# A change to a kernel

A Trainium2 kernel in raw Bass. Each change is traced through the code before it is run; then its result is given, and at the end why.

## The inputs

From the reference program:

~~~python
kernel_name = 'mk_vit_tower_d2_tok_img1024_r4_e45bf7'
~~~

The reference program's inputs, by name, type and shape:

~~~text
x: float32 [32, 3, 96, 96]
L0_tok_W_lin: float32 [256, 768]
L0_tok_b_lin: float32 [256]
L0_tok_class_token: float32 [1, 1, 256]
L0_tok_position_embeddings: float32 [1, 37, 256]
L0_attn_wq: float32 [16, 64, 256]
L0_attn_wk: float32 [16, 64, 256]
L0_attn_wv: float32 [16, 64, 256]
L0_attn_wo: float32 [256, 1024]
L0_ffn_w1: float32 [256, 1024]
L0_ffn_b1: float32 [1024]
L0_ffn_w2: float32 [1024, 256]
L0_ffn_b2: float32 [256]
L1_attn_Wq: float32 [256, 1024]
L1_attn_Wk: float32 [256, 1024]
L1_attn_Wv: float32 [256, 1024]
L1_attn_Wo: float32 [1024, 256]
L1_attn_bo: float32 [256]
L1_ffn_gate_weight: float32 [8, 256]
L1_ffn_w1: float32 [8, 1024, 256]
L1_ffn_b1: float32 [8, 1024]
L1_ffn_w2: float32 [8, 256, 1024]
L1_ffn_b2: float32 [8, 256]
~~~

## The kernel

This version passes the check below. Parts that the changes do not touch are left out, as marked.

~~~python
from contextlib import ExitStack
import concourse.bass as bass
from concourse import mybir
F32 = mybir.dt.float32
F32R = mybir.dt.float32r
BF16 = mybir.dt.bfloat16
I32 = mybir.dt.int32
ALU = mybir.AluOpType
ACT = mybir.ActivationFunctionType
AX_X = mybir.AxisListType.X
P = 128
B, C, IMG, PATCH = 32, 3, 96, 16
SIDE = IMG // PATCH
TOK = SIDE * SIDE + 1
D = 256
KD = D // P
KF = C * PATCH * PATCH // P
HEADS, DH = 16, 64
HD = HEADS * DH
KO = HD // P
FF = 1024
KH = FF // P
E = 8
TOPK = 4 * 256 * 6
NLOG = B * TOK * E
GI = 3
GW = GI * TOK + 1
NG = -(-B // GI)
NTOK = [min(GI, B - g * GI) * TOK for g in range(NG)]
T = (NG - 1) * GW + NTOK[-1]
GC = 3
CW = GC * GW
NC = -(-NG // GC)
CHUNKS = [(c * CW, min(CW, T - c * CW)) for c in range(NC)]
GROUPS = [list(range(c * GC, min((c + 1) * GC, NG))) for c in range(NC)]
QH = 4
NQ = HEADS // QH
QUADS = [(c, g, t) for c in range(NC) for g in GROUPS[c] for t in range(NQ)]
EPS = 1e-5
UNIT = 256.0
MAGIC = 1.5 * 2.0 ** 23
KNOT = 64.0
MAGIC_KNOT = MAGIC * KNOT
# ... lines 44 to 51 left out
S_B2M = S_B1M + E * KH
S_GATE = S_B2M + KD * E
S_END = S_GATE + KD * E
PIECE = KD * 1024
WSLOTS = 4
def vit_tower(nc, x, w_lin, weights, small, ident_in, mask_in, out):
    with ExitStack() as ctx:
        def sb(name, shape, dt=F32):
            return ctx.enter_context(nc.sbuf_tensor(name, shape, dt))
        def sem(name):
            return ctx.enter_context(nc.semaphore(name))
        h = sb("h", [P, KD, T])
        xn = sb("xn", [P, 2, KD, T], F32R)
        wslot = sb("wslot", [P, WSLOTS, 2, PIECE], F32R)
        raw = sb("raw", [P, 2, PIECE])
        hid = sb("hid", [P, 2, 2, KH * CW], F32R)
        work = sb("work", [P, HEADS, CW])
        vbuf = sb("vbuf", [P, 2, HD])
        probs = sb("probs", [P, 3, QH * GW])
        probsT = sb("probsT", [P, 2, QH * GW])
        xc = sb("xc", [P, 2, KD, CW])
        sq = sb("sq", [P, KD, CW])
        rs = sb("rs", [P, CW])
        rt = sb("rt", [P, CW])
        prm = sb("prm", [P, S_END])
# ... lines 77 to 79 left out
        gateR = sb("gateR", [P, 2, KD * E], F32R)
        ident = sb("ident", [P, P])
        identb = sb("identb", [P, P], BF16)
        maskf = sb("maskf", [P, 2, GW])
# ... lines 84 to 91 stand in the diff
        rsum = sb("rsum", [P, 4 * QH])
        logits = sb("logits", [P, NG * E])
        keys = sb("keys", [P, NG * E])
# ... lines 95 to 100 left out
        found = sb("found", [P, 1], I32)
        tryb = sb("tryb", [P, 1], I32)
        newb = sb("newb", [P, 1], I32)
        bank = {n: ctx.enter_context(nc.psum_tensor(n, [P, 512], F32))
                for n in ("D0", "D1", "S0", "S1", "T0", "T1", "O0", "O1")}
        BD = [bank["D0"], bank["D1"]]
        BS = [bank["S0"], bank["S1"]]
        BT = [bank["T0"], bank["T1"]]
        BO = [bank["O0"], bank["O1"]]
        BH = BD + BS
        small_in = sem("small_in")
        mats_in = sem("mats_in")
# ... lines 113 to 119 stand in the diff
        pool_line = sem("pool_line")
        consts = sem("consts")
        params = sem("params")
        masks = sem("masks")
        emb_mm = sem("emb_mm")
        h_set = sem("h_set")
        pads = sem("pads")
        ln_mean = [sem(f"ln_mean{n}") for n in range(4)]
        ln_xc = [sem(f"ln_xc{n}") for n in range(4)]
        ln_sq = [sem(f"ln_sq{n}") for n in range(4)]
        ln_var = [sem(f"ln_var{n}") for n in range(4)]
        ln_ln = [sem(f"ln_ln{n}") for n in range(4)]
        ln_rs = [sem(f"ln_rs{n}") for n in range(4)]
# ... lines 133 to 139 stand in the diff
        s_mm = [sem(f"s_mm{n}") for n in range(2)]
# ... lines 141 to 149 left out
        h_attn = [sem(f"h_attn{n}") for n in range(2)]
        ff1_mm = sem("ff1_mm")
        ff_t = sem("ff_t")
# ... lines 153 to 155 left out
        ff_knot = sem("ff_knot")
        ff_y0 = sem("ff_y0")
        ff_y1 = sem("ff_y1")
# ... lines 159 to 164 stand in the diff
        ff2_mm = sem("ff2_mm")
        ff2_ev = sem("ff2_ev")
        h_ff = sem("h_ff")
        log_mm = sem("log_mm")
# ... lines 169 to 172 left out
        gb_act = sem("gb_act")
# ... lines 174 to 177 left out
        m2_mm = sem("m2_mm")
        m_y = sem("m_y")
        h_moe = sem("h_moe")
        stored = sem("stored")
        FIRST_W = 1 + NC
        NSTART = FIRST_W + 2
        NPIECE = FIRST_W + len(weights)
        def piece_split(i):
            return (start_split, i + 1) if i < NSTART else (pool_split, i - NSTART + 1)
# ... lines 187 to 195 left out
        def place_free(i):
            if i < FIRST_W:
                return (emb_mm, KD * (i - 2)) if i >= 3 else None
            j = i - FIRST_W
            if j < WSLOTS - 1:
                return None
            return [(emb_mm, KD * NC),
                    (qk_mm[0], 16 * (NC - 1) + 8), (qk_mm[0], 16 * NC), (v_mm[0], 2 * NG), (out_mm[0], KD * NC),
                    (ff1_mm, KH * NC), (ff2_mm, KD * NC),
                    (qk_mm[1], 16 * (NC - 1) + 8), (qk_mm[1], 16 * NC), (v_mm[1], 2 * NG), (out_mm[1], KD * NC),
                    ][j - 3] if j < 14 else ((m1_mm, m2_mm)[j % 2], (KH, KD)[j % 2] * NC * ((j - 14) // 2 + 1))
        W_QKVO = [0, 6]
        W_FF, W_MOE = 4, 10
# ... lines 209 to 214 left out
        def cols(g):
            return slice(g * GW, g * GW + NTOK[g])
        def ff_bufs(s):
            w = CHUNKS[s // KH][1]
            return [work[:, 5 * (s % 3) + k, 0:w] for k in range(5)]
        def ff_pool_diff(pool, s):
# ... lines 221 to 226 stand in the diff
            nc.gpsimd.tensor_tensor(y0, y0, v, ALU.add).then_inc(ff_sum, 1)
        def moe_add(pool, e, c, dc):
            a, w = CHUNKS[c]
            j = (e * NC + c) * KD + dc
            pool.wait_ge(m_y, j + 1)
            if j >= KD * NC:
# ... lines 233 to 238 stand in the diff
            return work[:, 4 + j % 4, :]
        def moe_gate(e, c):
            return work[:, 8 + (e % 2) * NC + c, :]
        def heads_out(k, c, t, a, nt):
            m = QH * (t // 2)
# ... lines 244 to 249 stand in the diff
            sp.dma_start(prm[:, :], small).then_inc(small_in, 16)
            for i in range(NPIECE):
                if i >= 2:
                    sp.wait_ge(*piece_split(i - 2))
# ... lines 254 to 272 left out
        @block.gpsimd
# ... lines 274 to 326 stand in the diff
                        pe.wait_ge(h_set, KD * (c - 1) + dc + 1)
                    wl = [wslot[:, WSLOTS - 1, k, 0:KF * D].rearrange("p (a n) -> p a n", n=D) for k in range(2)]
                    split_products(pe, BD[dc][:, 0:w],
# ... lines 330 to 358 stand in the diff
                    a, w = CHUNKS[c]
                    pe.wait_ge(ln_out[n], c + 1)
                    for m in range(2 * KO):
                        j = 2 * KO * c + m
# ... lines 363 to 383 stand in the diff
                                       lambda i: normed(i, cols(g)),
                                       lambda i: [weight(v_w, k, HD)[:, i, half * 512:(half + 1) * 512]
                                                  for k in range(2)], KD, v_mm[l])
                def scores(q):
# ... lines 388 to 395 stand in the diff
                    pe.matmul(bank4, identb[0:nt, 0:nt], maskb[0:nt, l, :, 0:nt], start=True, stop=False,
                              skip_group_check=True)
                    r = DH * (t % 2)
                    for i, hd in enumerate(heads(t)):
                        mm = pe.matmul(BS[q % 2][0:nt, i * GW:i * GW + nt],
                                       work[r:r + DH, hd // 2, a:a + nt], work[r:r + DH, KO + hd // 2, a:a + nt],
                                       start=False, stop=(i == QH - 1), skip_group_check=True)
                    mm.then_inc(s_mm[l], 1)
                def transposes(q):
# ... lines 405 to 410 stand in the diff
                        mm = pe.transpose(BT[q % 2][0:nt, i * GW:i * GW + nt],
                                          probs[0:nt, q % 3, i * GW:i * GW + nt], ident[0:nt, 0:nt])
                    mm.then_inc(t_mm[l], 1)
# ... lines 414 to 439 left out
                for c in range(NC):
                    project_qk(c)
                    mine = [q for q in range(len(QUADS)) if QUADS[q][0] == c]
                    for q in mine + [mine[-1] + 1, mine[-1] + 2, mine[-1] + 3]:
# ... lines 444 to 448 left out
                            transposes(q - 2)
# ... lines 450 to 459 stand in the diff
                if c == 0:
                    wait_weight(pe, W_FF)
                for m in range(KH):
                    s = KH * c + m
                    if s >= 4:
                        pe.wait_ge(ff_t, s - 3)
# ... lines 466 to 471 stand in the diff
                if c == 0:
                    wait_weight(pe, W_FF + 1)
                for dc in range(KD):
                    if c >= 1:
                        pe.wait_ge(ff2_ev, KD * (c - 1) + dc + 1)
# ... lines 477 to 497 stand in the diff
                          stop=True).then_inc(cnt_mm, 1)
            def moe_up(e, c):
                a, w = CHUNKS[c]
                if c == 0:
                    wait_weight(pe, W_MOE + 2 * e)
                for m in range(KH):
                    s = (e * NC + c) * KH + m
                    if s >= 4:
                        pe.wait_ge(m_gelu, s - 3)
# ... lines 507 to 515 stand in the diff
                    if j >= 2:
                        pe.wait_ge(gb_act, j - 1)
# ... lines 518 to 524 left out
            def moe_down(e, c):
# ... lines 526 to 530 left out
                for dc in range(KD):
                    if j >= 1:
                        pe.wait_ge(m_y, KD * (j - 1) + dc + 1)
# ... lines 534 to 544 stand in the diff
                    spread_gates(e)
                if n >= 1:
                    moe_down(*steps[n - 1])
            moe_down(*steps[-1])
        @block.scalar
        def _(act):
            done = [0]
            def link(ins):
                done[0] += 1
                ins.then_inc(act_line, 1)
                act.wait_ge(act_line, done[0])
            def high_part(i):
                act.wait_ge(raw_in[i % 2], 16 * (i // 2 + 1))
                if place_free(i):
                    act.wait_ge(*place_free(i))
                nc.scalar.activation(piece_place(i)[0], raw[:, i % 2, 0:piece_size(i)],
                                     ACT.Copy).then_inc(high_ready, 1)
            for i in range(FIRST_W):
# ... lines 563 to 592 stand in the diff
                        act.wait_ge(o_mm[l], NQ * (g - 1))
                    nc.scalar.activation(vbuf[0:NTOK[g], g % 2, 0:512], BD[0][0:NTOK[g], :],
                                         ACT.Copy).then_inc(v_act[l], 1)
# ... lines 596 to 607 left out
                def high_out(pair):
# ... lines 609 to 613 left out
                    nc.scalar.activation(heads_out(0, c, t, a, nt), out_pair(pair, nt),
# ... lines 615 to 620 stand in the diff
                            move_v(QUADS[q][1])
                        if q in mine:
# ... lines 623 to 633 stand in the diff
                if s >= 3:
                    act.wait_ge(ff_sum, s - 2)
                nc.scalar.activation(v, BH[s % 4][:, 0:CHUNKS[s // KH][1]], ACT.Identity,
                                     bias=b1u[:, s % KH:s % KH + 1], scale=UNIT).then_inc(ff_t, 1)
            def ff_shape(s):
# ... lines 639 to 644 left out
                nc.scalar.activation(v, v, ACT.Relu, scale=0.25).then_inc(ff_relu, 1)
# ... lines 646 to 663 stand in the diff
                    act.wait_ge(gb_mm, j + 1)
                    if e >= 2:
                        act.wait_ge(m_y, KD * ((e - 2) * NC + c + 1))
                    nc.scalar.activation(moe_gate(e, c)[:, 0:w], BT[j % 2][:, 0:w], ACT.Copy).then_inc(gb_act, 1)
            for s in range(E * NC * KH):
# ... lines 669 to 679 stand in the diff
            done = [0]
# ... lines 681 to 684 left out
            def link(ins):
                dve.wait_ge(dve_line, tick(ins))
# ... lines 687 to 705 left out
            def set_h(c):
                for dc in range(KD):
                    dve.wait_ge(emb_mm, KD * c + dc + 1)
                    for g in GROUPS[c]:
                        ni = NTOK[g] // TOK
                        a = g * GW - CHUNKS[c][0]
                        ins = nc.vector.tensor_tensor(
                            h[:, dc, cols(g)].rearrange("p (i n) -> p i n", n=TOK),
# ... lines 714 to 719 stand in the diff
            for c in range(NC):
# ... lines 721 to 726 stand in the diff
                for i in range(QH):
                    ins = nc.vector.tensor_copy(maskb[:, l, i, :], maskf[:, l, :])
            ins.then_inc(masks, 1)
# ... lines 730 to 766 stand in the diff
                        dve.wait_ge(o_mm[l], NQ * (g - 1))
                    nc.vector.tensor_copy(vbuf[0:NTOK[g], g % 2, 512:HD], BD[1][0:NTOK[g], :]).then_inc(v_dve[l], 1)
# ... lines 769 to 803 left out
                def add_out(c):
                    a, w = CHUNKS[c]
                    for dc in range(KD):
                        dve.wait_ge(out_mm[l], KD * c + dc + 1)
                        if l == 0:
                            ins = nc.vector.tensor_tensor(h[:, dc, a:a + w], BD[dc][:, 0:w], h[:, dc, a:a + w],
                                                          ALU.add)
                        else:
                            ins = nc.vector.scalar_tensor_tensor(
                                h[:, dc, a:a + w], BD[dc][:, 0:w], prm[:, S_BO + dc:S_BO + dc + 1],
# ... lines 814 to 820 stand in the diff
# ... lines 821 to 827 left out
# ... lines 828 to 838 stand in the diff
                dve.wait_ge(ff_t, s + 1)
                nc.vector.tensor_scalar(v, v, MAGIC, MAGIC, ALU.add, ALU.subtract).then_inc(ff_v, 1)
# ... lines 841 to 855 stand in the diff
                v, a, kn, y0, y1 = ff_bufs(s)
                c, m = s // KH, s % KH
                w = CHUNKS[c][1]
# ... lines 859 to 866 left out
            def ff_out(c):
                a, w = CHUNKS[c]
                for dc in range(KD):
                    dve.wait_ge(ff2_mm, KD * c + dc + 1)
                    t = rt[:, 0:w]
                    nc.vector.tensor_scalar(t, BO[dc][:, 0:w], b2u[:, dc:dc + 1], MAGIC, ALU.add,
                                            ALU.add).then_inc(ff2_ev, 1)
                    dve.wait_ge(ff2_ev, KD * c + dc + 1)
# ... lines 875 to 880 stand in the diff
                if s >= 1:
                    ff_interp(s - 1)
                if s < NS:
# ... lines 884 to 902 stand in the diff
                    link(nc.vector.tensor_scalar(tryb[:, :], found[:, :], 1 << bit, None, ALU.bitwise_or))
                src, than = (logits, 0.0) if i == 0 else (keys, tryb[:, 0:1].bitcast(F32))
                nc.vector.tensor_scalar(below[:, :], src[:, :], than, None, ALU.is_lt, ALU.add,
                                        accum_out=count[:, i % 2:i % 2 + 1]).then_inc(cnt_ready, 1)
                dve.wait_ge(cnt_mm, i + 1)
                total = BT[1][:, 0:1]
                if i == 0:
                    link(nc.vector.tensor_scalar(sign[:, :], total, TOPK / D, -2.0, ALU.is_ge, ALU.mult))
                    link(nc.vector.tensor_scalar(sign[:, :], sign[:, :], 1.0, None, ALU.add))
                    link(nc.vector.tensor_scalar(rank[:, :], sign[:, :], (2 * TOPK - NLOG - 1) / (2 * D),
                                                 (NLOG + 1) / (2 * D), ALU.mult, ALU.add))
                    for rows, a, b in ((NTOK[0], 0, full), (NTOK[-1], full, NG * E)):
                        link(nc.vector.tensor_scalar(keys[0:rows, a:b], logits[0:rows, a:b], sign[0:rows, 0:1],
                                                     None, ALU.mult))
                else:
                    link(nc.vector.tensor_scalar(newb[:, :], total, rank[:, 0:1], float(1 << bit), ALU.is_lt,
                                                 ALU.mult))
                    link(nc.vector.tensor_tensor(found[:, :], found[:, :], newb[:, :], ALU.bitwise_or))
            def gate():
                link(nc.vector.tensor_scalar(kth[:, :], found[:, :].bitcast(F32), sign[:, 0:1], None, ALU.mult))
                link(nc.vector.scalar_tensor_tensor(gates[0:NTOK[0], 0:full], logits[0:NTOK[0], 0:full],
                                                    kth[0:NTOK[0], 0:1], logits[0:NTOK[0], 0:full],
                                                    ALU.is_ge, ALU.mult))
                nc.vector.scalar_tensor_tensor(gates[0:NTOK[-1], full:], logits[0:NTOK[-1], full:],
                                               kth[0:NTOK[-1], 0:1], logits[0:NTOK[-1], full:],
                                               ALU.is_ge, ALU.mult).then_inc(gates_ready, 1)
            def moe_split(s):
# ... lines 930 to 933 left out
                if j >= 2:
                    dve.wait_ge(m2_mm, KD * (j - 1))
                high, low = (hid[:, j % 2, k, m * CW:m * CW + w] for k in range(2))
                nc.vector.tensor_copy(high, moe_g(s)[:, 0:w]).then_inc(m_high, 1)
# ... lines 938 to 962 stand in the diff
# ... lines 963 to 1007 left out
~~~

## The check

Each version is built for the chip and then run in the instruction-level simulator with its race detector on. The run must end, and the outputs must be finite and agree with the reference within bounds. A version can fail by a data race, a semaphore race, a deadlock, NaN or inf, wrong values, a read of memory that it has not written, or a refusal by the build. The simulator fills memory that was never written with NaN and refuses most reads of bytes that still belong to an earlier tile.

## Change 1, to the kernel above

~~~diff
--- before.py
+++ after.py
@@ -84,8 +84,8 @@
         maskb = sb("maskb", [P, 2, QH, GW], BF16)
         mean_w = sb("mean_w", [P, P])
         c_eps = sb("c_eps", [P, 1])
-        c_zero = sb("c_zero", [P, 1])
-        c_knot = sb("c_knot", [P, 1])
+        c_knot0 = sb("c_knot0", [P, 1])
+        c_knot1 = sb("c_knot1", [P, 1])
         negmax = sb("negmax", [P, 4 * QH])
         maxes = sb("maxes", [P, 4 * QH])
         sums = sb("sums", [P, 4 * QH])
@@ -113,7 +113,6 @@
         raw_in = [sem("raw_in0"), sem("raw_in1")]
         high_ready = sem("high_ready")
         start_split = sem("start_split")
-        pool_high = sem("pool_high")
         pool_split = sem("pool_split")
         dve_line = sem("dve_line")
         act_line = sem("act_line")
@@ -133,7 +132,6 @@
         ln_out = [sem(f"ln_out{n}") for n in range(4)]
         qk_mm = [sem(f"qk_mm{n}") for n in range(2)]
         qk_act = [sem(f"qk_act{n}") for n in range(2)]
-        qk_dve = [sem(f"qk_dve{n}") for n in range(2)]
         v_mm = [sem(f"v_mm{n}") for n in range(2)]
         v_act = [sem(f"v_act{n}") for n in range(2)]
         v_dve = [sem(f"v_dve{n}") for n in range(2)]
@@ -159,6 +157,7 @@
         ff_dy = sem("ff_dy")
         ff_frac = sem("ff_frac")
         ff_lin = sem("ff_lin")
+        y0_gated = sem("y0_gated")
         ff_q = sem("ff_q")
         ff_sum = sem("ff_sum")
         ff_hid = sem("ff_hid")
@@ -221,6 +220,9 @@
             v, a, kn, y0, y1 = ff_bufs(s)
             pool.wait_ge(ff_y1, s + 1)
             nc.gpsimd.tensor_tensor(y1, y1, y0, ALU.subtract).then_inc(ff_dy, 1)
+            pool.wait_ge(ff_dy, s + 1)
+            pool.wait_ge(ff_frac, s + 1)
+            nc.gpsimd.tensor_tensor(a, a, y1, ALU.mult).then_inc(ff_lin, 1)
         def ff_pool_sum(pool, s):
             v, a, kn, y0, y1 = ff_bufs(s)
             pool.wait_ge(ff_q, s + 1)
@@ -233,6 +235,17 @@
                 pool.wait_ge(h_moe, j - KD * NC + 1)
             nc.gpsimd.tensor_tensor(h[:, dc, a:a + w], h[:, dc, a:a + w], moe_y(j)[:, 0:w],
                                     ALU.add).then_inc(h_moe, 1)
+        def moe_first(pool, j):
+            c, dc = j // KD, j % KD
+            a, w = CHUNKS[c]
+            pool.wait_ge(gb_act, c + 1)
+            pool.wait_ge(m_y, j + 1)
+            y = moe_y0(j)[:, 0:w]
+            nc.gpsimd.tensor_tensor(y, y, moe_gate(0, c)[:, 0:w], ALU.mult).then_inc(y0_gated, 1)
+            pool.wait_ge(y0_gated, j + 1)
+            nc.gpsimd.tensor_tensor(h[:, dc, a:a + w], h[:, dc, a:a + w], y, ALU.add).then_inc(h_moe, 1)
+        def moe_y0(j):
+            return vbuf[:, j // 3, j % 3 * CW:(j % 3 + 1) * CW] if j < 6 else probs[:, j - 6, 0:CW]
         def moe_g(s):
             return work[:, s % 4, :]
         def moe_y(j):
@@ -244,6 +257,8 @@
             return hid[:, c % 2, k, :].rearrange("p (m n) -> p m n", n=CW)[:, m:m + QH, a:a + nt]
         def out_pair(pair, nt):
             return BO[pair % 2][:, 0:QH * GW].rearrange("p (m n) -> p m n", n=GW)[:, :, 0:nt]
+        def qk_sides(l, c):
+            return [(2 * l, 2), (2 * l, 3)] if c == 0 else [(2 * l + 1, c - 1)]
         block = ctx.enter_context(nc.Block())
         @block.sync
         def _(sp):
@@ -274,53 +289,55 @@
         def _(pool):
             nc.gpsimd.memset(mean_w[:, :], 1.0 / D).then_inc(consts, 1)
             nc.gpsimd.memset(c_eps[:, :], EPS).then_inc(consts, 1)
-            nc.gpsimd.memset(c_zero[:, :], 0.0).then_inc(consts, 1)
-            nc.gpsimd.memset(c_knot[:, :], -KNOT / UNIT).then_inc(consts, 1)
+            nc.gpsimd.memset(c_knot0[:, :], MAGIC_KNOT / UNIT).then_inc(consts, 1)
+            nc.gpsimd.memset(c_knot1[:, :], (MAGIC_KNOT - KNOT) / UNIT).then_inc(consts, 1)
             nc.gpsimd.memset(logits[:, :], BIG).then_inc(consts, 1)
             nc.gpsimd.memset(keys[:, :], BIG).then_inc(consts, 1)
             nc.gpsimd.memset(gates[:, :], 0.0).then_inc(consts, 1)
             def split(i):
-                pool.wait_ge(raw_in[i % 2], 16 * (i // 2 + 1))
-                if place_free(i):
-                    pool.wait_ge(*place_free(i))
+                pool.wait_ge(high_ready, i + 1)
                 high, low = piece_place(i)
-                nc.gpsimd.tensor_copy(high, raw[:, i % 2, :]).then_inc(pool_high, 1)
-                pool.wait_ge(pool_high, i - NSTART + 1)
                 nc.gpsimd.tensor_tensor(low, raw[:, i % 2, :], high.bitcast(F32),
                                         ALU.subtract).then_inc(pool_split, 1)
-            for i in range(NSTART, FIRST_W + 6):
+            for i in range(NSTART, FIRST_W + W_FF + 2):
                 split(i)
             for s in range(KH * NC + 1):
+                if s in (KH, 2 * KH):
+                    split(FIRST_W + W_FF + 2 + s // KH - 1)
                 if s >= 1:
                     ff_pool_sum(pool, s - 1)
                 if s < KH * NC:
                     ff_pool_diff(pool, s)
-            for i in range(FIRST_W + 6, FIRST_W + W_MOE + 4):
+            for i in range(FIRST_W + 8, FIRST_W + W_MOE + 4):
                 split(i)
-            for e in range(E):
+            for e in range(1, E):
                 for c in range(NC):
-                    if c == 0 and e >= 1 and e + 1 < E:
+                    if c == 0 and e + 1 < E:
                         for i in (2, 3):
                             split(FIRST_W + W_MOE + 2 * e + i)
+                    if e == 1 and c == 0:
+                        for j in range(KD * NC):
+                            moe_first(pool, j)
                     for dc in range(KD):
                         moe_add(pool, e, c, dc)
-        def split_products(pe, psum, w, xs, n, last_sem=None):
+        def split_products(pe, psum, w, xs, n, last_sem, between=None):
             k = 0
             for i in range(n):
                 (wh, wl), (xh, xl) = w(i), xs(i)
                 for a, b in ((wh, xh), (wh, xl), (wl, xh)):
                     mm = pe.matmul(psum, a, b, start=(k == 0), stop=(k == 3 * n - 1))
                     k += 1
-            if last_sem is not None:
-                mm.then_inc(last_sem, 1)
+                if between is not None and i == n // 2 - 1:
+                    between()
+            mm.then_inc(last_sem, 1)
         @block.tensor
         def _(pe):
             def hidden(slot, kk, a, w):
                 return [hid[:, slot, k, kk * CW + a:kk * CW + a + w] for k in range(2)]
             def normed(kk, sl):
                 return [xn[:, k, kk, sl] for k in range(2)]
-            pe.wait_ge(*piece_split(0))
-            for c, (a, w) in enumerate(CHUNKS):
+            def embed(c):
+                a, w = CHUNKS[c]
                 pe.wait_ge(*piece_split(1 + c))
                 for dc in range(KD):
                     if c >= 1:
@@ -330,29 +347,25 @@
                                    lambda i: [t[:, i, dc * P:(dc + 1) * P] for t in wl],
                                    lambda i: [hid[:, c % 2, k, i * w:(i + 1) * w] for k in range(2)],
                                    KF, emb_mm)
-            def layernorm(n, source, per):
-                if n == 0:
-                    pe.wait_ge(consts, 1)
-                def variance(c):
-                    a, w = CHUNKS[c]
-                    pe.wait_ge(ln_sq[n], c + 1)
-                    if c >= 2:
-                        pe.wait_ge(ln_rs[n], c - 1)
-                    for k in range(KD):
-                        mm = pe.matmul(BT[c % 2][:, 0:w], mean_w[:, :], sq[:, k, 0:w],
-                                       start=(k == 0), stop=(k == KD - 1))
-                    mm.then_inc(ln_var[n], 1)
-                for c, (a, w) in enumerate(CHUNKS):
-                    pe.wait_ge(source, per * (c + 1))
-                    if c >= 2:
-                        pe.wait_ge(ln_xc[n], c - 1)
-                    for k in range(KD):
-                        mm = pe.matmul(BS[c % 2][:, 0:w], mean_w[:, :], h[:, k, a:a + w],
-                                       start=(k == 0), stop=(k == KD - 1))
-                    mm.then_inc(ln_mean[n], 1)
-                    if c >= 1:
-                        variance(c - 1)
-                variance(NC - 1)
+            NORMED = [h_set, h_attn[0], h_ff, h_attn[1]]
+            def mean(n, c):
+                a, w = CHUNKS[c]
+                pe.wait_ge(NORMED[n], KD * (c + 1))
+                if c >= 1:
+                    pe.wait_ge(ln_xc[n], c)
+                for k in range(KD):
+                    mm = pe.matmul(BT[0][:, 0:w], mean_w[:, :], h[:, k, a:a + w],
+                                   start=(k == 0), stop=(k == KD - 1))
+                mm.then_inc(ln_mean[n], 1)
+            def variance(n, c):
+                a, w = CHUNKS[c]
+                pe.wait_ge(ln_sq[n], c + 1)
+                if c >= 1:
+                    pe.wait_ge(ln_out[n], c)
+                for k in range(KD):
+                    mm = pe.matmul(BT[1][:, 0:w], mean_w[:, :], sq[:, k, 0:w],
+                                   start=(k == 0), stop=(k == KD - 1))
+                mm.then_inc(ln_var[n], 1)
             def attention(l, n):
                 q_w, k_w, v_w, o_w = (W_QKVO[l] + i for i in range(4))
                 def project_qk(c):
@@ -363,21 +376,26 @@
                         wj = (q_w, k_w)[m // KO]
                         if c == 0 and m % KO == 0:
                             wait_weight(pe, wj)
-                        if j >= 2:
-                            pe.wait_ge((qk_act, qk_dve)[j % 2][l], j // 2)
-                        if m < 2 and c >= 1:
+                        if m >= 4:
+                            pe.wait_ge(qk_act[l], j - 3)
+                        elif m < 2 and c >= 1:
                             pe.wait_ge(h_attn[l], KD * (c - 1) + m + 1)
                         mc = m % KO
-                        split_products(pe, BD[m % 2][:, 0:w],
+                        split_products(pe, BH[m % 4][:, 0:w],
                                        lambda i: [weight(wj, k, HD)[:, i, mc * P:(mc + 1) * P] for k in range(2)],
                                        lambda i: normed(i, slice(a, a + w)), KD, qk_mm[l])
+                        for k, side in enumerate(qk_sides(l, c)):
+                            if m == 8 * k:
+                                mean(*side)
+                            if m == 8 * k + 4:
+                                variance(*side)
                 def project_v(g):
                     if g == 0:
                         wait_weight(pe, v_w)
                     c = g // GC
                     for half in range(2):
                         if g % GC == 0:
-                            pe.wait_ge((qk_act, qk_dve)[half][l], KO * (c + 1))
+                            pe.wait_ge(qk_act[l], 2 * KO * (c + 1))
                         else:
                             pe.wait_ge((v_act, v_dve)[half][l], g)
                         split_products(pe, BD[half][0:NTOK[g], :],
@@ -388,8 +406,7 @@
                     c, g, t = QUADS[q]
                     nt, a = NTOK[g], g * GW - CHUNKS[c][0]
                     if t == 0 and g % GC == 0:
-                        pe.wait_ge(qk_act[l], KO * (c + 1))
-                        pe.wait_ge(qk_dve[l], KO * (c + 1))
+                        pe.wait_ge(qk_act[l], 2 * KO * (c + 1))
                     if q >= 2:
                         pe.wait_ge(s_exp[l], QH * (q - 1))
                     bank4 = BS[q % 2][0:nt, 0:QH * GW].rearrange("p (h n) -> p h n", h=QH)[:, :, 0:nt]
@@ -405,6 +422,8 @@
                     c, g, t = QUADS[q]
                     nt = NTOK[g]
                     pe.wait_ge(p_norm[l], q + 1)
+                    if t == 0 and g % GC == 0:
+                        pe.wait_ge(ln_out[qk_sides(l, c)[-1][0]], qk_sides(l, c)[-1][1] + 1)
                     if q >= 2:
                         pe.wait_ge(t_dve[l], q - 1)
                     for i in range(QH):
@@ -450,10 +469,18 @@
                         if q - 3 in mine:
                             values(q - 3)
                     project_out(c)
-            layernorm(0, h_set, KD)
+            pe.wait_ge(*piece_split(0))
+            embed(0)
+            embed(1)
+            pe.wait_ge(consts, 1)
+            mean(0, 0)
+            embed(2)
+            variance(0, 0)
+            mean(0, 1)
+            embed(3)
+            variance(0, 1)
             pe.wait_ge(masks, 2)
             attention(0, 0)
-            layernorm(1, h_attn[0], KD)
             def ff_up(c):
                 a, w = CHUNKS[c]
                 pe.wait_ge(ln_out[1], c + 1)
@@ -466,6 +493,12 @@
                     split_products(pe, BH[s % 4][:, 0:w],
                                    lambda i: [weight(W_FF, k, FF)[:, i, m * P:(m + 1) * P] for k in range(2)],
                                    lambda i: normed(i, slice(a, a + w)), KD, ff1_mm)
+                    if c == 0 and m == 0:
+                        mean(1, 3)
+                    if c == 0 and m == 4:
+                        variance(1, 3)
+                    if c >= 2 and m == 5:
+                        mean(2, c - 2)
             def ff_down(c):
                 a, w = CHUNKS[c]
                 pe.wait_ge(ff_hid, KH * (c + 1))
@@ -477,21 +510,23 @@
                     split_products(pe, BO[dc][:, 0:w],
                                    lambda i: [weight(W_FF + 1, k, D)[:, i, dc * P:(dc + 1) * P] for k in range(2)],
                                    lambda i: hidden(c % 2, i, 0, w), KH, ff2_mm)
+                    if c >= 1 and c <= 2 and dc == 0:
+                        variance(2, c - 1)
             for c in range(NC):
                 ff_up(c)
                 if c >= 1:
                     ff_down(c - 1)
             ff_down(NC - 1)
-            layernorm(2, h_ff, KD)
             attention(1, 2)
-            layernorm(3, h_attn[1], KD)
-            pe.wait_ge(params, 5)
-            for g in range(NG):
-                pe.wait_ge(ln_out[3], g // GC + 1)
-                split_products(pe, BO[0][0:NTOK[g], g * E:(g + 1) * E],
-                               lambda i: normed(i, cols(g)),
-                               lambda i: [gateR[:, k, i * E:(i + 1) * E] for k in range(2)], KD,
-                               log_mm)
+            mean(3, 3)
+            def router():
+                pe.wait_ge(params, 5)
+                for g in range(NG):
+                    pe.wait_ge(ln_out[3], g // GC + 1)
+                    split_products(pe, BO[0][0:NTOK[g], g * E:(g + 1) * E],
+                                   lambda i: normed(i, cols(g)),
+                                   lambda i: [gateR[:, k, i * E:(i + 1) * E] for k in range(2)], KD,
+                                   log_mm)
             def sum_counts(i):
                 pe.wait_ge(cnt_ready, i + 1)
                 pe.matmul(BT[1][:, 0:1], mean_w[:, :], count[:, i % 2:i % 2 + 1], start=True,
@@ -507,9 +542,10 @@
                     split_products(pe, BH[s % 4][:, 0:w],
                                    lambda i: [weight(W_MOE + 2 * e, k, FF)[:, i, m * P:(m + 1) * P] for k in range(2)],
                                    lambda i: normed(i, slice(a, a + w)), KD, m1_mm)
-                    if s < 16:
-                        sum_counts(2 * s)
-                        sum_counts(2 * s + 1)
+                    if s == 4:
+                        variance(3, 3)
+                    if m % 2 and 1 <= e * NC + c <= 4:
+                        sum_counts(8 * (e * NC + c - 1) + m // 2)
             def spread_gates(e):
                 for c, (a, w) in enumerate(CHUNKS):
                     j = e * NC + c
@@ -534,11 +570,16 @@
                     split_products(pe, BO[dc][:, 0:w],
                                    lambda i: [weight(W_MOE + 2 * e + 1, k, D)[:, i, dc * P:(dc + 1) * P]
                                               for k in range(2)],
-                                   lambda i: hidden(j % 2, i, 0, w), KH, m2_mm)
+                                   lambda i: hidden(j % 2, i, 0, w), KH, m2_mm,
+                                   between=(lambda: sum_counts(8 * j + 4 + 2 * dc)) if e == 0 else None)
+                    if e == 0:
+                        sum_counts(8 * j + 5 + 2 * dc)
             steps = [(e, c) for e in range(E) for c in range(NC)]
             for n, (e, c) in enumerate(steps):
                 moe_up(e, c)
-                if n == 1:
+                if n == 0:
+                    router()
+                if n == NC + 1:
                     pe.wait_ge(gates_ready, 1)
                     spread_gates(0)
                 if c == 1 and e >= 1:
@@ -563,30 +604,32 @@
                 high_part(i)
             act.wait_ge(consts, 7)
             act.wait_ge(small_in, 16)
-            def layernorm(n):
-                def square(c):
-                    w = CHUNKS[c][1]
-                    act.wait_ge(ln_xc[n], c + 1)
-                    if c >= 1:
-                        act.wait_ge(ln_var[n], c)
-                    nc.scalar.activation(sq[:, :, 0:w], xc[:, c % 2, :, 0:w], ACT.Square).then_inc(ln_sq[n], 1)
-                square(0)
-                for c, (a, w) in enumerate(CHUNKS):
-                    act.wait_ge(ln_var[n], c + 1)
-                    if c >= 1:
-                        act.wait_ge(ln_out[n], c)
-                    nc.scalar.activation(rt[:, 0:w], BT[c % 2][:, 0:w], ACT.Ln,
-                                         bias=c_eps[:, 0:1]).then_inc(ln_ln[n], 1)
-                    act.wait_ge(ln_ln[n], c + 1)
-                    nc.scalar.activation(rs[:, 0:w], rt[:, 0:w], ACT.Exp, scale=-0.5).then_inc(ln_rs[n], 1)
-                    if c + 1 < NC:
-                        square(c + 1)
+            def square(n, c):
+                w = CHUNKS[c][1]
+                act.wait_ge(ln_xc[n], c + 1)
+                if c >= 1:
+                    act.wait_ge(ln_var[n], c)
+                nc.scalar.activation(sq[:, :, 0:w], xc[:, c % 2, :, 0:w], ACT.Square).then_inc(ln_sq[n], 1)
+            def inv_root(n, c):
+                w = CHUNKS[c][1]
+                act.wait_ge(ln_var[n], c + 1)
+                if c >= 1:
+                    act.wait_ge(ln_out[n], c)
+                nc.scalar.activation(rt[:, 0:w], BT[1][:, 0:w], ACT.Ln,
+                                     bias=c_eps[:, 0:1]).then_inc(ln_ln[n], 1)
+                act.wait_ge(ln_ln[n], c + 1)
+                nc.scalar.activation(rs[:, 0:w], rt[:, 0:w], ACT.Exp, scale=-0.5).then_inc(ln_rs[n], 1)
             def attention(l):
                 def move_q(c):
                     w = CHUNKS[c][1]
-                    for m in range(0, 2 * KO, 2):
+                    for m in range(2 * KO):
                         act.wait_ge(qk_mm[l], 2 * KO * c + m + 1)
-                        nc.scalar.activation(work[:, m, 0:w], BD[0][:, 0:w], ACT.Copy).then_inc(qk_act[l], 1)
+                        nc.scalar.activation(work[:, m, 0:w], BH[m % 4][:, 0:w], ACT.Copy).then_inc(qk_act[l], 1)
+                        for k, side in enumerate(qk_sides(l, c)):
+                            if m == 8 * k + 2:
+                                square(*side)
+                            if m == 8 * k + 5:
+                                inv_root(*side)
                 def move_v(g):
                     act.wait_ge(v_mm[l], 2 * g + 1)
                     if g >= 2:
@@ -615,6 +658,9 @@
                                          ACT.Copy).then_inc(o_high[l], 1)
                 for c in range(NC):
                     move_q(c)
+                    if c == NC - 1:
+                        high_part(FIRST_W + W_QKVO[l] + 4)
+                        high_part(FIRST_W + W_QKVO[l] + 5)
                     mine = [q for q in range(len(QUADS)) if QUADS[q][0] == c]
                     for q in mine + [mine[-1] + 1, mine[-1] + 2, mine[-1] + 3]:
                         if q in mine and QUADS[q][2] == 0:
@@ -623,11 +669,13 @@
                             exps(q)
                         if q - 3 in mine and q % 2 == 0:
                             high_out((q - 3) // 2)
-            layernorm(0)
-            for i in range(FIRST_W, NSTART):
+            square(0, 0)
+            inv_root(0, 0)
+            square(0, 1)
+            inv_root(0, 1)
+            for i in range(FIRST_W, FIRST_W + 4):
                 high_part(i)
             attention(0)
-            layernorm(1)
             def ff_load(s):
                 v, a, kn, y0, y1 = ff_bufs(s)
                 act.wait_ge(ff1_mm, s + 1)
@@ -646,18 +694,29 @@
             def ff_knots(s):
                 v, a, kn, y0, y1 = ff_bufs(s)
                 act.wait_ge(ff_knot, s + 1)
-                nc.scalar.activation(y0, kn, ACT.Gelu, scale=-1.0 / UNIT).then_inc(ff_y0, 1)
-                nc.scalar.activation(y1, kn, ACT.Gelu, bias=c_knot[:, 0:1], scale=-1.0 / UNIT).then_inc(ff_y1, 1)
+                nc.scalar.activation(y0, kn, ACT.Gelu, bias=c_knot0[:, 0:1], scale=-1.0 / UNIT).then_inc(ff_y0, 1)
+                nc.scalar.activation(y1, kn, ACT.Gelu, bias=c_knot1[:, 0:1], scale=-1.0 / UNIT).then_inc(ff_y1, 1)
             NS = KH * NC
             ff_load(0)
+            square(1, 3)
             for s in range(NS):
                 ff_shape(s)
                 if s + 1 < NS:
                     ff_load(s + 1)
                 ff_knots(s)
-            layernorm(2)
+                if s == 3:
+                    inv_root(1, 3)
+                if s % KH == 1 and s // KH in (1, 2):
+                    high_part(FIRST_W + W_FF + 1 + s // KH)
+                if s % KH == 7 and s // KH >= 2:
+                    square(2, s // KH - 2)
+                if s % KH == 1 and s // KH == 3:
+                    inv_root(2, 0)
+            inv_root(2, 1)
+            for i in (8, 9):
+                high_part(FIRST_W + i)
             attention(1)
-            layernorm(3)
+            square(3, 3)
             def spread(e):
                 for c, (a, w) in enumerate(CHUNKS):
                     j = e * NC + c
@@ -669,11 +728,19 @@
                 e, c, m = s // (NC * KH), s // KH % NC, s % KH
                 w = CHUNKS[c][1]
                 act.wait_ge(m1_mm, s + 1)
+                if s == 6:
+                    inv_root(3, 3)
+                if s in (10, 12):
+                    high_part(FIRST_W + W_MOE + s // 2 - 3)
+                if e >= 1 and e + 1 < E and c == 0 and m in (1, 4):
+                    high_part(FIRST_W + W_MOE + 2 * e + 2 + m // 4)
                 if s >= 4:
                     act.wait_ge(m_hid, s - 3)
                 nc.scalar.activation(moe_g(s)[:, 0:w], BH[s % 4][:, 0:w], ACT.Gelu_apprx_tanh,
                                      bias=prm[:, S_B1M + e * KH + m:S_B1M + e * KH + m + 1]).then_inc(m_gelu, 1)
-                if c == 1 and m == KH - 1:
+                if c == 1 and m == KH - 1 and e >= 1:
+                    if e == 1:
+                        spread(0)
                     spread(e)
         @block.vector
         def _(dve):
@@ -714,6 +781,26 @@
                             BD[dc][:, a:a + NTOK[g]].rearrange("p (i n) -> p i n", n=TOK),
                             addT[:, dc:dc + 1, :].to_broadcast([P, ni, TOK]), ALU.add)
                     ins.then_inc(h_set, 1)
+            def center(n, c):
+                a, w = CHUNKS[c]
+                dve.wait_ge(ln_mean[n], c + 1)
+                mean = BT[0][:, 0:w].rearrange("p (a n) -> p a n", a=1).to_broadcast([P, KD, w])
+                nc.vector.tensor_tensor(xc[:, c % 2, :, 0:w], h[:, :, a:a + w], mean,
+                                        ALU.subtract).then_inc(ln_xc[n], 1)
+            def finish(n, c):
+                a, w = CHUNKS[c]
+                dve.wait_ge(ln_rs[n], c + 1)
+                r, t = rs[:, 0:w], rt[:, 0:w]
+                link(nc.vector.tensor_tensor(t, r, r, ALU.mult))
+                link(nc.vector.scalar_tensor_tensor(t, BT[1][:, 0:w], EPS, t, ALU.add, ALU.mult))
+                link(nc.vector.tensor_scalar(t, t, -0.5, 1.5, ALU.mult, ALU.add))
+                link(nc.vector.tensor_tensor(r, t, r, ALU.mult))
+                x2 = xc[:, c % 2, :, 0:w]
+                rb = rs[:, 0:w].rearrange("p (a n) -> p a n", a=1).to_broadcast([P, KD, w])
+                link(nc.vector.tensor_tensor(x2, x2, rb, ALU.mult))
+                link(nc.vector.tensor_copy(xn[:, 0, :, a:a + w], x2))
+                nc.vector.tensor_tensor(xn[:, 1, :, a:a + w], x2, xn[:, 0, :, a:a + w].bitcast(F32),
+                                        ALU.subtract).then_inc(ln_out[n], 1)
             low_part(0)
             low_part(1)
             dve.wait_ge(params, 3)
@@ -721,6 +808,10 @@
                 if c + 2 < FIRST_W:
                     low_part(c + 2)
                 set_h(c)
+                if c >= 1 and c <= 2:
+                    center(0, c - 1)
+                if c >= 2:
+                    finish(0, c - 2)
             dve.wait_ge(mats_in, 32)
             nc.vector.tensor_copy(identb[:, :], ident[:, :]).then_inc(masks, 1)
             for l in range(2):
@@ -730,37 +821,7 @@
             dve.wait_ge(emb_mm, KD * NC)
             nc.vector.memset(hid[:, :, :, :].rearrange("p s k (m n) -> p (s k m) n", n=GW)[:, :, GW - 1:GW].bitcast(F32),
                              0.0).then_inc(pads, 1)
-            def layernorm(n):
-                def center(c):
-                    a, w = CHUNKS[c]
-                    dve.wait_ge(ln_mean[n], c + 1)
-                    if c >= 2:
-                        dve.wait_ge(ln_out[n], c - 1)
-                    mean = BS[c % 2][:, 0:w].rearrange("p (a n) -> p a n", a=1).to_broadcast([P, KD, w])
-                    nc.vector.tensor_tensor(xc[:, c % 2, :, 0:w], h[:, :, a:a + w], mean,
-                                            ALU.subtract).then_inc(ln_xc[n], 1)
-                center(0)
-                for c, (a, w) in enumerate(CHUNKS):
-                    if c + 1 < NC:
-                        center(c + 1)
-                    dve.wait_ge(ln_rs[n], c + 1)
-                    r, t = rs[:, 0:w], rt[:, 0:w]
-                    link(nc.vector.tensor_tensor(t, r, r, ALU.mult))
-                    link(nc.vector.scalar_tensor_tensor(t, BT[c % 2][:, 0:w], EPS, t, ALU.add, ALU.mult))
-                    link(nc.vector.tensor_scalar(t, t, -0.5, 1.5, ALU.mult, ALU.add))
-                    link(nc.vector.tensor_tensor(r, t, r, ALU.mult))
-                    x2 = xc[:, c % 2, :, 0:w]
-                    rb = rs[:, 0:w].rearrange("p (a n) -> p a n", a=1).to_broadcast([P, KD, w])
-                    link(nc.vector.tensor_tensor(x2, x2, rb, ALU.mult))
-                    link(nc.vector.tensor_copy(xn[:, 0, :, a:a + w], x2))
-                    nc.vector.tensor_tensor(xn[:, 1, :, a:a + w], x2, xn[:, 0, :, a:a + w].bitcast(F32),
-                                            ALU.subtract).then_inc(ln_out[n], 1)
             def attention(l):
-                def move_k(c):
-                    w = CHUNKS[c][1]
-                    for m in range(1, 2 * KO, 2):
-                        dve.wait_ge(qk_mm[l], 2 * KO * c + m + 1)
-                        nc.vector.tensor_copy(work[:, m, 0:w], BD[1][:, 0:w]).then_inc(qk_dve[l], 1)
                 def move_v(g):
                     dve.wait_ge(v_mm[l], 2 * g + 2)
                     if g >= 2:
@@ -814,7 +875,9 @@
                                 h[:, dc, a:a + w], ALU.add, ALU.add)
                         ins.then_inc(h_attn[l], 1)
                 for c in range(NC):
-                    move_k(c)
+                    for side in qk_sides(l, c):
+                        center(*side)
+                        finish(*side)
                     mine = [q for q in range(len(QUADS)) if QUADS[q][0] == c]
                     for q in mine + [mine[-1] + 1, mine[-1] + 2, mine[-1] + 3]:
                         if q in mine and QUADS[q][2] == 0:
@@ -828,11 +891,9 @@
                         if q - 3 in mine and q % 2 == 0:
                             low_out((q - 3) // 2)
                     add_out(c)
-            layernorm(0)
             for i in range(FIRST_W, NSTART):
                 low_part(i)
             attention(0)
-            layernorm(1)
             NS = KH * NC
             def ff_round(s):
                 v = ff_bufs(s)[0]
@@ -841,15 +902,11 @@
             def ff_find(s):
                 v, a, kn, y0, y1 = ff_bufs(s)
                 dve.wait_ge(ff_abs, s + 1)
-                link(nc.vector.tensor_scalar(a, a, 16 * KNOT, (KNOT - 1) / 2, ALU.min, ALU.subtract))
-                nc.vector.tensor_scalar(kn, a, MAGIC_KNOT, MAGIC_KNOT, ALU.add, ALU.subtract).then_inc(ff_knot, 1)
+                nc.vector.tensor_scalar(kn, a, -(KNOT - 1) / 2, MAGIC_KNOT, ALU.add, ALU.add).then_inc(ff_knot, 1)
                 dve.wait_ge(ff_knot, s + 1)
-                nc.vector.tensor_tensor(a, kn, a, ALU.subtract).then_inc(ff_frac, 1)
+                nc.vector.scalar_tensor_tensor(a, kn, MAGIC_KNOT, a, ALU.subtract, ALU.subtract).then_inc(ff_frac, 1)
             def ff_interp(s):
                 v, a, kn, y0, y1 = ff_bufs(s)
-                dve.wait_ge(ff_dy, s + 1)
-                dve.wait_ge(ff_frac, s + 1)
-                nc.vector.scalar_tensor_tensor(a, a, -(KNOT - 1) / 2, y1, ALU.add, ALU.mult).then_inc(ff_lin, 1)
                 dve.wait_ge(ff_lin, s + 1)
                 nc.vector.scalar_tensor_tensor(y0, y0, KNOT, a, ALU.mult, ALU.subtract).then_inc(ff_q, 1)
             def ff_store(s):
@@ -875,6 +932,7 @@
                     link(nc.vector.tensor_scalar(t, t, MAGIC, 1.0 / UNIT, ALU.subtract, ALU.mult))
                     nc.vector.tensor_tensor(h[:, dc, a:a + w], h[:, dc, a:a + w], t, ALU.add).then_inc(h_ff, 1)
                     dve.wait_ge(h_ff, KD * c + dc + 1)
+            center(1, 3)
             for s in range(NS + 1):
                 if s < NS:
                     ff_round(s)
@@ -884,19 +942,26 @@
                     ff_find(s)
                 if s >= 1:
                     ff_store(s - 1)
-                if s >= 2 * KH and s % KH == 2:
+                if s == 4:
+                    finish(1, 3)
+                if 2 * KH <= s < NS and s % KH == 2:
                     ff_out(s // KH - 2)
+                if 2 * KH <= s < NS and s % KH == 7:
+                    center(2, s // KH - 2)
+                if s == 3 * KH + 2:
+                    finish(2, 0)
+            finish(2, 1)
             ff_out(NC - 2)
             ff_out(NC - 1)
-            layernorm(2)
             attention(1)
-            layernorm(3)
+            center(3, 3)
             full = (NG - 1) * E
-            dve.wait_ge(log_mm, NG)
-            dve.wait_ge(consts, 7)
-            link(nc.vector.tensor_copy(logits[0:NTOK[0], 0:full], BO[0][0:NTOK[0], 0:full]))
-            link(nc.vector.tensor_copy(logits[0:NTOK[-1], full:], BO[0][0:NTOK[-1], full:NG * E]))
-            link(nc.vector.memset(found[:, :], 0))
+            def start_search():
+                dve.wait_ge(log_mm, NG)
+                dve.wait_ge(consts, 7)
+                link(nc.vector.tensor_copy(logits[0:NTOK[0], 0:full], BO[0][0:NTOK[0], 0:full]))
+                link(nc.vector.tensor_copy(logits[0:NTOK[-1], full:], BO[0][0:NTOK[-1], full:NG * E]))
+                link(nc.vector.memset(found[:, :], 0))
             def search(i):
                 if i > 0:
                     bit = 31 - i
@@ -938,25 +1003,41 @@
                 dve.wait_ge(m_high, s + 1)
                 nc.vector.tensor_tensor(low, moe_g(s)[:, 0:w], high.bitcast(F32), ALU.subtract).then_inc(m_hid, 1)
             def moe_out(e, c):
+                for dc in range(KD):
+                    moe_out1(e, c, dc)
+            def moe_out1(e, c, dc):
                 w = CHUNKS[c][1]
-                for dc in range(KD):
+                if True:
                     j = (e * NC + c) * KD + dc
                     dve.wait_ge(m2_mm, j + 1)
+                    if e == 0:
+                        nc.vector.tensor_scalar(moe_y0(j)[:, 0:w], BO[dc][:, 0:w],
+                                                prm[:, S_B2M + dc * E:S_B2M + dc * E + 1], None,
+                                                ALU.add).then_inc(m_y, 1)
+                        return
                     dve.wait_ge(gb_act, e * NC + c + 1)
-                    if j >= 4:
-                        dve.wait_ge(h_moe, j - 3)
+                    dve.wait_ge(h_moe, max(j - 3, 1))
                     nc.vector.scalar_tensor_tensor(
                         moe_y(j)[:, 0:w], BO[dc][:, 0:w], prm[:, S_B2M + dc * E + e:S_B2M + dc * E + e + 1],
                         moe_gate(e, c)[:, 0:w], ALU.add, ALU.mult).then_inc(m_y, 1)
             steps = [(e, c) for e in range(E) for c in range(NC)]
             for s in range(E * NC * KH):
-                if s < 16:
-                    search(2 * s)
-                    search(2 * s + 1)
-                if s == 15:
-                    gate()
+                n, m = s // KH, s % KH
                 moe_split(s)
-                if s % KH == 4 and s >= 2 * KH:
+                if s == 5:
+                    finish(3, 3)
+                if s == KH - 1:
+                    start_search()
+                if m % 2 and 1 <= n <= 4:
+                    search(8 * (n - 1) + m // 2)
+                if m == KH - 1 and 1 <= n <= 4:
+                    for i in range(4, 8):
+                        search(8 * (n - 1) + i)
+                        if i % 2:
+                            moe_out1(*steps[n - 1], (i - 4) // 2)
+                    if n == 4:
+                        gate()
+                if s % KH == 4 and s >= (NC + 2) * KH:
                     moe_out(*steps[s // KH - 2])
             moe_out(*steps[-2])
             moe_out(*steps[-1])
~~~

### Trace

1. Hunks in order:
 - `c_zero`/`c_knot` become `c_knot0`/`c_knot1`.
 - Semaphores `pool_high` and `qk_dve` go; `y0_gated` is added.
 - `ff_pool_diff` gains the multiply that increments `ff_lin`.
 - `moe_first` and `moe_y0` (in `vbuf` and `probs`) and `qk_sides` are added.
 - Pool `split` keeps only the low half and waits on `high_ready`. Its calls move: two now sit in the FF loop.
 - `split_products` gains `between`.
 - PE layernorm becomes `mean` (BT[0]) and `variance` (BT[1]), interleaved with embed, QK, FF and MoE.
 - QK projections rotate over the four `BH` banks and ACT alone copies them out.
 - Router and search move into the MoE steps.
 - ACT takes all `high_part` calls, spread over the phases.
 - DVE `center`/`finish` are interleaved, and `ff_find`/`ff_interp` are reshaped.

2. Sizes. GW = 3·37+1 = 112, NG = 11, CW = 336, NC = 4, with chunk widths 336, 336, 336, 186. FIRST_W = 5, NSTART = 7, KH = 8, W_FF = 4, W_MOE = 10, NS = 32.

3. Start phase: can embed and the first two norms block each other? PE runs embed 0, embed 1, mean(0,0), embed 2, variance(0,0), mean(0,1), embed 3, variance(0,1). DVE at c=1 does `low_part(3)`, `set_h(1)`, `center(0,0)`. At c=2 it does `low_part(4)`, `set_h(2)`, `center(0,1)`, `finish(0,0)`. mean(0,1) needs `ln_xc[0] >= 1` from c=1, and embed 3 needs piece 4, split at the start of c=2. ACT reaches `square(0,0)` after `high_part(4)`, which needs `emb_mm >= 4`, i.e. embed 1. Every wait points backwards.

4. May QK product m=0 of layer 0 overwrite BD[0] before `set_h(3)` has read it? `ln_out[0] >= 1` does not cover that, since `finish(0,0)` comes before `set_h(3)`. The line that does is `pe.wait_ge(masks, 2)`: both increments follow the whole `set_h` loop on DVE, whose queue the Trainium skill describes as strict FIFO.

5. QK rotation. For m ≥ 4 the wait `qk_act[l] >= j - 3` covers the copy of m-4 from the same bank. For c ≥ 1, m = 2 and 3 write BS without a fresh wait. PE has by then waited `p_norm` for the last quads, and that follows the exponentials that read BS. m = 0 and 1 wait `h_attn`.

6. Side norms in QK, c=0. PE does mean(0,2) at m=0, variance(0,2) at m=4, mean(0,3) at m=8, variance(0,3) at m=12. ACT does square after copy 2, inv_root after copy 5, then after copies 10 and 13. PE product 13 needs `qk_act >= 10`, and ACT has copied 0..10 before it reaches the second square, so the chain advances. The first transposes of a chunk wait `ln_out`, which frees BT.

7. The scratch `rt` in FF: can `inv_root(2,0)` on ACT meet `ff_out(1)` on DVE? ACT issues it at the end of s=25. DVE runs `ff_out(1)` at s=26 after `ff_find(26)`, which waits `ff_abs >= 27`. The line incrementing `ff_abs` is left out. If it stands in `ff_shape`, as the order of the printed code suggests, ACT has passed `inv_root` by then. This stays open on that unseen line.

8. Pieces: are all highs made in order on ACT? Pieces 0..4 come first, then `range(FIRST_W, FIRST_W + 4)` gives 5..8. In `attention(0)` at c=3 come `FIRST_W + 4` and `+ 5`, i.e. 9 and 10. `high_ready` is then 11. Piece 11 comes from the FF loop: `if s % KH == 1 and s // KH in (1, 2): high_part(FIRST_W + W_FF + 1 + s // KH)`, whose first hit is s=9, with index 5+4+1+1 = 11. That call raises `high_ready` to 12.

9. The Pool side. Before the FF loop it splits 7..10. In the loop, `if s in (KH, 2 * KH): split(FIRST_W + W_FF + 2 + s // KH - 1)` fires at s=8 with index 5+4+2+1-1 = 11. It opens with `pool.wait_ge(high_ready, i + 1)`, i.e. `>= 12`. It stands before `ff_pool_sum(pool, s - 1)`, so sum 7 sits behind it on the Pool queue. Through Pool iteration 7 the sums issued are 0..6, so `ff_sum` is 7.

10. Can ACT reach the end of its iteration 9 with `ff_sum` at 7? Its order there is `ff_shape(9)`, `ff_load(10)`, `ff_knots(9)`, then `high_part(11)`. `ff_load(s)` holds `if s >= 3: act.wait_ge(ff_sum, s - 2)`, so `ff_load(10)` needs `ff_sum >= 8`. The eighth increment is `ff_pool_sum(7)`.

11. Testing for another source. `ff_sum` is raised by `nc.gpsimd.tensor_tensor(y0, y0, v, ALU.add).then_inc(ff_sum, 1)`, one per call, and the only calls shown are in this loop. `high_ready` comes from ACT's `high_part`, whose every printed call is counted in step 8. The earlier trip confirms the margin: `ff_load(9)` at ACT iteration 8 needs `ff_sum >= 7`, which sum 6 supplies. One trip later the need is 8.

12. The cycle follows. Pool waits for `high_ready` 12, which ACT gives only after `ff_load(10)`. `ff_load(10)` needs `ff_sum` 8, which Pool gives only after the split. Engine queues are in order, so neither passes. DVE then stalls too: `ff_round(10)` waits for `ff_t` 11, which `ff_load(10)` would give. The old loop had no split inside it, and Pool made its own highs, so this ring is new.

13. Remaining places, briefly. The same shape recurs at Pool s=16 against ACT s=17, but is never reached. `ff_lin` on Pool waits its own `ff_dy` and `ff_frac`, and its operands are SBUF tensors, legal for GpSimd. `c_knot0` and `c_knot1` are memset by Pool, and ACT waits `consts` 7, matching seven memsets. `kn` now keeps MAGIC_KNOT, which `ff_frac` subtracts and the Gelu bias cancels. The MoE reordering lies after the stall.

14. Weighing: the stall in steps 8 to 12 depends on no timing and rests on printed lines. The `rt` question of step 7 concerns a later trip, s=25, that is never reached. No earlier access was found unordered. The forecast is that all engines end up blocked in the first layer's FF, around s=8 to 10, and the run stops as a deadlock.

Verdict before the run: it deadlocks (chance of passing: 3 in 100).

### Result

The version failed with a data race.

~~~text
PsumBankConflict: PSUM bank conflict (core 0): PE WRITE(D0) and the earlier DVE READ(D0) both use PSUM bank 0, partitions 0-31, and nothing orders them: the earlier instruction is DVE instruction #363 and engine PE is only synchronized with DVE instructions through #362.
Prior Instruction I-11359 : DVE TensorTensor wait:S[out_mm0]>=7 out=[dt.float32@h_set+1008:[[2388, 128], [1, 186]]] in=[dt.float32@D0_set:[[512, 128], [1, 186]], dt.float32@h_set+1008:[[2388, 128], [1, 186]]] op=AluOpType.add  update:S[h_attn0]++1
Current Instruction I-2444 :  PE Matmult wait:S[pool_split]>=3 out=[dt.float32@D0_set:[[512, 128], [1, 336]]] in=[dt.float32r@xn_set:[[4776, 128], [1, 336]], dt.float32r@wslot_set:[[16384, 128], [1, 128]]] start_tensor_calc=True stop_tensor_calc=False tile_size=(128, 128) tile_position=(0, 0) 
~~~

## Trying a fix

The message pairs DVE's layer-0 `add_out(3)`, dc 0 (`out_mm0` 7 = KD*3+1, raising `h_attn0` to 7), with PE's `ff_up(0)`, m = 0: `pool_split` 3 is piece 9, and `BH[0]` is D0. The old layernorm waited for all `h_attn[0]`; now `mean(1, 3)` follows that product, and `ln_out[1] >= 1` precedes the read. PE needs `h_attn[0] >= 7` at that first product; `mean(1, 3)` covers D1, and `mean(3, 3)` covers MoE. At least three rings wait behind it. Step 12's split must follow Pool iteration 8. `variance(2, 0)` needs `square(2, 0)`, queued behind `ff_load(24)`, which needs `ff_up(3)`. `high_part(20)` at s = 36 needs `m2_mm` 8, behind `sum_counts(26)`, whose search needs Gelu 37.

~~~diff
--- before.py
+++ after.py
@@ -303,5 +303,5 @@
                 split(i)
             for s in range(KH * NC + 1):
-                if s in (KH, 2 * KH):
+                if s in (KH + 1, 2 * KH + 1):
                     split(FIRST_W + W_FF + 2 + s // KH - 1)
                 if s >= 1:
@@ -487,4 +487,5 @@
                 if c == 0:
                     wait_weight(pe, W_FF)
+                    pe.wait_ge(h_attn[0], KD * (NC - 1) + 1)
                 for m in range(KH):
                     s = KH * c + m
@@ -702,4 +703,6 @@
             for s in range(NS):
                 ff_shape(s)
+                if s % KH == 7 and s // KH >= 2:
+                    square(2, s // KH - 2)
                 if s + 1 < NS:
                     ff_load(s + 1)
@@ -709,6 +712,4 @@
                 if s % KH == 1 and s // KH in (1, 2):
                     high_part(FIRST_W + W_FF + 1 + s // KH)
-                if s % KH == 7 and s // KH >= 2:
-                    square(2, s // KH - 2)
                 if s % KH == 1 and s // KH == 3:
                     inv_root(2, 0)
@@ -733,6 +734,6 @@
                 if s in (10, 12):
                     high_part(FIRST_W + W_MOE + s // 2 - 3)
-                if e >= 1 and e + 1 < E and c == 0 and m in (1, 4):
-                    high_part(FIRST_W + W_MOE + 2 * e + 2 + m // 4)
+                if e >= 1 and e + 1 < E and (c, m) in ((0, 1), (1, 0)):
+                    high_part(FIRST_W + W_MOE + 2 * e + 2 + c)
                 if s >= 4:
                     act.wait_ge(m_hid, s - 3)
~~~

The D0 read is now awaited, and `add_out(3)` needs nothing from FF. Pool's split at 9 follows sum 7 and difference 8, all that ACT's iteration 9 needs. Squares precede the next load, and piece 20 is made after `moe_down(0, 3)`. Piece order and counts stay. The main risk is a wait in a left-out line, or a buffer race in the late phases that no run has reached; these weigh moderately against an otherwise traced chain. Chance of passing: 68 in 100.

The patched version passed the check.

The run confirms the patch as a whole: it cures the D0 race; no chip ran it. No run tested the D0 wait or a ring hunk alone. "whose search needs Gelu 37" guesses at `moe_split`'s left-out lines; the placement of `square` likely rests on `ff_abs` being raised in `ff_shape`. The D0 wait gives up nothing sound, since the overlap that it removes was the fault itself. The last hunk also delays the high parts of pieces 22, 24, 26, 28 and 30, not only that of piece 20.

## Why change 1 failed

A TensorE write into a PSUM bank needs an order after the last reader of the same bank and quadrant. Before the change that order came from `layernorm(1, h_attn[0], KD)`, whose `pe.wait_ge(source, per * (c + 1))` reached `h_attn[0] >= 8` ahead of any FF product. `ln_out[1] >= 1` concerns chunk 0, and `if s >= 4` skips the first trips.

A chip is exposed too: the Trainium skill's PSUM page has TensorE writing and VectorE reading one bank and quadrant together as a `PSUM_COLLISION` with wrong data, and the hardware does not arbitrate. Whether the two overlap there is not run.

The trace in hindsight. No step visited the handoff from `project_out(3)` to `ff_up(0)`, yet step 14 says "No earlier access was found unordered." Step 1 recorded that PE's layernorm was taken apart, but no step listed the waits that left with it. Steps 4 and 5 did this bank check for QK only.

The ring between Pool and ACT in steps 8 to 12 recounts correctly. Step 12 is wrong about DVE, which does not reach `ff_round(10)`: at s = 8 `ff_store(7)` needs `ff_sum` 8, and sum 7, which gives it, stands behind the split. Step 11 is wrong that step 8 counts every printed call of `high_part`; the calls it leaves out come later in ACT's order, so they cannot free the ring. The ring was not seen, because the race at s = 0 stopped the run first. The patched version lacks it: the split moves to s = 9, after sum 7 and difference 8 are issued, and to s = 17. Step 13 passed over the rest of FF and MoE, where `variance(2, 0)` closes another ring on printed waits. The forecast therefore failed on a place left unread, not on a miscounted wait.

To carry over. When a phase between two users of a PSUM bank is deleted or interleaved, list the waits it carried and check that the next phase's first write to each bank is still ordered after the last reader, by its own wait or by an earlier one, especially where a guard such as `s >= 4` skips the first trips.
